# A change to a kernel

A Trainium2 kernel in raw Bass. Each change is traced through the code before it is run; then its result is given, and at the end why.

## The inputs

The reference program's inputs, by name, type and shape:

~~~text
x: float32 [3125, 128]
src: int32 [103125]
dst: int32 [103125]
edge_attr_16: float32 [103125, 16]
edge_weight: float32 [103125]
L0_gnn_W_enc: float32 [128, 128]
L0_gnn_b_enc: float32 [128]
L0_gnn_bn_gamma: float32 [128]
L0_gnn_bn_beta: float32 [128]
L0_gnn_bn_mean: float32 [128]
L0_gnn_bn_var: float32 [128]
L0_gnn_W1: float32 [128, 128]
L0_gnn_b1: float32 [128]
L0_gnn_W2: float32 [128, 128]
L0_gnn_b2: float32 [128]
L1_gnn_W_neigh: float32 [128, 128]
L1_gnn_W_self: float32 [128, 128]
L1_gnn_b_self: float32 [128]
L2_gnn_weights: float32 [5, 128, 128]
L2_gnn_biases: float32 [5, 128]
L2_gnn_edge_ws: float32 [5, 128, 16]
L2_gnn_edge_bs: float32 [5, 128]
L3_gnn_W: float32 [128, 128]
L3_gnn_edge_w: float32 [16, 128]
L3_gnn_b: float32 [128]
~~~

## The kernel

This version passes the check below. Parts that the changes do not touch are left out, as marked.

~~~python
from contextlib import ExitStack
import concourse.bass as bass
from concourse import mybir
import numpy as np
F32 = mybir.dt.float32
BF16 = mybir.dt.bfloat16
FP8 = mybir.dt.float8e4
I32 = mybir.dt.int32
ALU = mybir.AluOpType
ACT = mybir.ActivationFunctionType
AX = mybir.AxisListType
P = 128
N = 3125
NT = -(-N // P)
NP = NT * P
NLAST = N - (NT - 1) * P
E = 103125
EC = E // P
ET = EC + 1
ELAST = E - P * EC
EK = 16
EPS = 1e-5
SLOTS = 64
ROWS = E // SLOTS + 2
PAIRS = (NT + 1) // 2
COLS = PAIRS * P
CB = 8
CA_WEIGHT = 2
CG = 16
CLAST = -(-NLAST // (2 * CG)) * 2 * CG
NGRP = ((PAIRS - 1) * P + CLAST) // CG
NBAT = NGRP * CG // CB
U = 8
NU = -(-ET // U)
ELU = E - (NU - 1) * U * P
WIN = 76
UB = 15
USTEP = 31
WOFF = 22
CH = 4
CHUNKS = [(c, min(CH, NT - c)) for c in range(0, NT, CH)]
GROUPS = [slice(a, b) for a, b in ((0, 1), (1, 3), (3, 7), (7, 13), (13, 19), (19, NT))]
NSG = len(GROUPS)
PK = EK + 2
GT = 5
NG = NT // GT
DUMP = NP
LN_STAGES = (2, 3, 8)
NONE, WEIGHT, ATTR, PROD = range(4)
def quick_constants():
    c = np.zeros((P, 4 * P + 1 + 2 * NT), np.float32)
    c[:, 0:P] = np.eye(P)
    c[:, P:2 * P] = 1.0
    c[:, 2 * P:3 * P] = np.arange(P)[None, :]
    c[:, 3 * P:4 * P] = np.triu(np.ones((P, P)), 1)
    c[:, 4 * P] = np.arange(P)
    c[:, 4 * P + 1:] = -5.0
    c[0:SLOTS, 4 * P + 1:4 * P + 1 + NT] = np.arange(NT)
    c[SLOTS:, 4 * P + 1 + NT:] = np.arange(NT)
    base = np.zeros((1, NU * U), np.float32)
    base[0] = np.repeat(USTEP * np.arange(NU) - WOFF, U)
    return {"c_quick": c, "c_base": base}
def dense_items():
    out = []
    for st, who in (("enc", "act"), ("gcn1", "act"), ("gcn2", "dve"), ("self", "dve")):
        out += [(st, c, w, who) for c, w in CHUNKS]
    out += [("neigh", 2 * q, min(2, NT - 2 * q), "dve") for q in range(PAIRS)]
    for l in range(5):
        out += [(f"edge{l}", c, w, "act" if l < 4 else "dve") for c, w in CHUNKS]
    out += [("last", c, w, "act") for c, w in CHUNKS]
    return out
def quick_program(nc, a, out, verdict, sems):
    with ExitStack() as ctx:
        def sb(name, shape, dt=F32):
            return ctx.enter_context(nc.sbuf_tensor("quick_" + name, shape, dt))
        def sem(name):
            return sems.enter_context(nc.semaphore("quick_" + name))
# ... lines 78 to 80 left out
        ident, ones, iota, below = (const[:, i * P:(i + 1) * P] for i in range(4))
        A8 = sb("A8", [P, NT, NP], FP8)
        X = sb("X", [P, NT, P])
        T = sb("T", [P, NT, P])
        T3 = sb("T3", [P, NT, 3, P], BF16)
        PTc = sb("PTc", [P, 2, CH * P])
        W = sb("W", [P, 11, P])
        WEDGE = sb("WEDGE", [EK + 3, 5, P])
# ... lines 89 to 110 left out
        RAW = work[:, 0:2 * NT * P].bitcast(I32).rearrange("p (j s) -> p j s", j=NT)
        RAW_W = work[:, 0:2 * NT * P].rearrange("p (j s) -> p j s", j=NT)[:, :, 2 * SLOTS:4 * SLOTS]
# ... lines 113 to 115 left out
        WRAW = big[:, 3800:4056].rearrange("p (b f) -> p b f", b=2)
        EWR = big[:, 4056:4136].rearrange("p (l k) -> p l k", l=5)
# ... lines 118 to 141 left out
        bias = big[0:1, 11800:11800 + 4 * P].rearrange("p (r f) -> p r f", r=4)
# ... lines 143 to 146 left out
        AW = big[:, :].rearrange("p (b j c) -> p b j c", b=4, j=NT)
        T3B = big[:, NP:NP + 3 * NT * P // 2].bitcast(BF16).rearrange("p (j k f) -> p j k f", j=NT, k=3)
        AUG = big[0:EK + 3, 0:NP]
# ... lines 150 to 152 left out
        G = big[:, 2 * NP:2 * NP + 3 * U * P].rearrange("p (b t f) -> p b t f", b=3, t=U)
        EWB = big[:, 3 * NP:3 * NP + U * P].rearrange("p (t f) -> p t f", t=U)
# ... lines 155 to 157 left out
        ps = ctx.enter_context(nc.psum_tensor("quick_ps", [P, 8, 512], F32))
        psb = ps[:, :, :].rearrange("p b c -> p (b c)").bitcast(BF16).rearrange("p (b c) -> p b c", b=8)
        rows_d = nc.dram_tensor("quick_rows", [ROWS, 4 * SLOTS], I32).ap()
        low_d = nc.dram_tensor("quick_low", [1, NU * U * P], BF16).ap()
        roots_d = nc.dram_tensor("quick_roots", [3, NP], F32).ap()
        table_d = nc.dram_tensor("quick_table", [NP, P], F32).ap()
        wlist_d = nc.dram_tensor("quick_wlist", [P, 5, COLS], BF16).ap()
        loaded = sem("loaded")
# ... lines 166 to 168 left out
        pos_in = sem("pos_in")
        dst_in = sem("dst_in")
        pos_ready = sem("pos_ready")
        pos_turned = sem("pos_turned")
        turned_taken = sem("turned_taken")
        hist_ready = sem("hist_ready")
        hist_used = sem("hist_used")
        row_counted = sem("row_counted")
        ptr_ready = sem("ptr_ready")
        ptr_go = sem("ptr_go")
        w_turned = sem("w_turned")
        root_asked = sem("root_asked")
        root_done = sem("root_done")
        dve_done = sem("dve_done")
        rows_ready = sem("rows_ready")
        lists_in = sem("lists_in")
        flat_ready = sem("flat_ready")
        turn_ready = sem("turn_ready")
        turn_taken = sem("turn_taken")
# ... lines 188 to 218 left out
        z_free_act = sem("z_free_act")
# ... lines 220 to 250 left out
        items = dense_items()
        NI = len(items)
        first_item, item_count, place = {}, {}, []
# ... lines 254 to 258 left out
        def z_taken(k):
            who = items[k][3]
            return {"act": z_free_act, "dve": z_free_dve}[who], sum(i[3] == who for i in items[:k + 1])
        def before(k):
            return max((i for i in range(k) if slot[i] == slot[k]), default=None)
        STAGES = list(first_item)
        SPLITS = ["gcn1", "gcn2", "edge0"]
        SOURCE = {"gcn1": "enc", "gcn2": "gcn1", "edge0": "neigh"}
        def p_bank(k):
            return ps[:, slot[k], :]
        def z_bank(k):
            return ps[:, 2 + slot[k], :]
        def parts_of(st):
            return T3B if st in ("edge1", "edge3") else T3
        def columns(k):
            _, c, w, _ = items[k]
            return w * P if c + w < NT else (w - 1) * P + NLAST
        def chunk_base(l):
            return 3 * NSG + (l - 1) * len(CHUNKS)
        def tiles_done_act(st):
            return sum(item_count[s] for s in STAGES[:STAGES.index(st) + 1] if items[first_item[s]][3] == "act")
        LOADED = [0]
        block = ctx.enter_context(nc.Block())
        @block.sync
        def _(sp):
            def load(dst, src, arrived=loaded):
                LOADED[0] += arrived is loaded
                return sp.dma_start(dst, src).then_inc(arrived, 16)
            load(const[:, :], a["c_quick"], pos_in)
            load(base[:, :], a["c_base"].broadcast_to([P, NU * U]), pos_in)
# ... lines 289 to 334 left out
            def low_load(u, r):
                sp.dma_start(low_in[:, r, :], low_d[0:1, bass.ds(u * (U * P), U * P)].broadcast_to([P, U * P])
                             ).then_inc(low_got[r], 16)
# ... lines 338 to 351 left out
            sp.dma_start(roots_d[2:3, :].rearrange("o (j p) -> p (o j)", p=P), deg[:, DIS2, :],
                         allow_slow_non_contiguous=True).then_inc(row_in, 16)
            sp.wait_ge(p_ready, first_item["gcn2"] + item_count["gcn2"])
            sp.dma_start(wlists[:, :, :], wlist_d[:, :, :]).then_inc(wl_in, 16)
            sp.wait_ge(p_ready, first_item["neigh"] + item_count["neigh"])
            sp.wait_ge(row_in, 32)
            sp.dma_start(AUG[EK + 1:EK + 3, :], roots_d[1:3, :]).then_inc(aug_rows, 16)
            sp.dma_start(b3_row, a["L3_gnn_b"].rearrange("(o d) -> o d", o=1).broadcast_to([P, P])).then_inc(aug_rows, 16)
            ea_d = a["edge_attr_16"]
            def unit(u, r, taken):
                sp.wait_ge(ea_taken, taken)
                sp.dma_start(ea_u[:, r, :, :], ea_d[bass.ds(u * (U * P), U * P), :].rearrange(
                    "(p t) k -> p t k", p=P)).then_inc(ea_in[r], 16)
            def all_units(base):
                with sp.Fori(0, NU // 3) as i:
                    for r in range(3):
                        unit(i * 3 + r, r, i * 3 + (r + 1 + base))
                unit(NU - 2, 0, NU - 2 + 1 + base)
                sp.wait_ge(ea_taken, NU + base)
                first, full = (NU - 1) * U * P, ELU // U
                sp.dma_start(ea_u[0:full, 1, :, :], ea_d[first:first + full * U, :].rearrange(
                    "(p t) k -> p t k", t=U)).then_inc(ea_in[1], 16)
                sp.dma_start(ea_u[full:full + 1, 1, 0:ELU - full * U, :], ea_d[first + full * U:E, :].rearrange(
                    "(p t) k -> p t k", p=1)).then_inc(ea_in[1], 16)
# ... lines 376 to 391 left out
        def wide(ap, n):
            return ap.unsqueeze(2).broadcast_to([ap.shape[0], ap.shape[1], n])
        def windows():
            step, over = USTEP * UB, WIN - USTEP
            copies, adds = [], []
            for b in range(-(-NU // UB)):
                lo = over if b else WOFF
                hi = min(step + over, NP - (step * b - WOFF))
                copies.append((b, lo, hi, step * b - WOFF + lo))
                if b:
                    adds.append((b, 0, over, step * b - WOFF))
            return copies, adds
        @block.gpsimd
        def _(pool):
            def gather(r, out_of, table, arrived):
                pool.sem_inc(scr, 1)
                for t in range(U):
                    pool.indirect_dma_start(out=out_of(r, t), out_offset=None, in_=table[:, :],
                                            in_offset=bass.IndirectOffsetOnAxis(ap=idx[:, r, t:t + 1], axis=0)
                                            ).then_inc(arrived[r], 16)
            pool.wait_ge(rows_ready, 1)
            pool.wait_ge(table_in, 8 * 16)
            for j in range(NT):
                pool.indirect_dma_start(out=RAW[:, j, :], out_offset=None, in_=rows_d[:, :],
                                        in_offset=bass.IndirectOffsetOnAxis(ap=row_i[:, 1, j:j + 1], axis=0)
                                        ).then_inc(lists_in, 16)
            pool.wait_ge(xw_out, 16 * item_count["last"])
            def rows_of(r, k):
                pool.wait_ge(gathered_used, k)
                pool.wait_ge(idx_ready, k)
                gather(r, lambda r, t: G[:, r, t, :], table_d, rows_got)
# ... lines 423 to 428 left out
        def _(v):
            n = [0]
            def link(ins, wait=True):
                n[0] += 1
                ins.then_inc(dve_done, 1)
                if wait:
                    v.wait_ge(dve_done, n[0])
# ... lines 436 to 456 left out
            def units_of(ap, half):
                return ap.rearrange("p (u t) -> p t u", t=U)[:, 4 * half:4 * half + 4, :]
            def turned(a_i, half):
                return ps[:, 4 + 2 * a_i + half, :].rearrange("p (t u) -> p t u", t=4)[:, :, 0:NU]
# ... lines 461 to 465 left out
            v.sem_inc(turned_taken, 1)
            def window_of(to, u):
                return tt(to, iota[:, 0:WIN].unsqueeze(1).broadcast_to([P, U, WIN]),
                          wide(rel_e[:, bass.ds(u * U, U)], WIN), ALU.is_equal)
            def hist_unit(u, r, k):
                v.wait_ge(hist_used, k)
                window_of(hist_hot[:, r, :, :], u).then_inc(hist_ready, 1)
# ... lines 473 to 489 left out
            link(v.tensor_reduce(flags[:, 0:1], not_less[:, :], AX.X, ALU.max), False)
            v.wait_ge(loaded, LOADED[0] * 16)
            link(v.tensor_copy(iota_b[:, :], iota), False)
            link(v.tensor_copy(ident_b[:, :], ident))
# ... lines 494 to 525 left out
            v.wait_ge(root_done, 1)
            link(v.tensor_copy(deg[:, SQ, :], root[:, 1, 0:NT]), False)
            link(v.reciprocal(deg[:, DIS, :], root[:, 1, 0:NT]), False)
            link(v.reciprocal(bn[:, 0, :], root_bn[:, 1, :]))
            link(tt(bn[:, 1, :], bn[:, 0, :], rows[:, 0, :], ALU.mult))
            link(tt(bn[:, 2, :], bn[:, 1, :], rows[:, 2, :], ALU.mult))
            link(tt(bn[:, 2, :], rows[:, 1, :], bn[:, 2, :], ALU.subtract))
            v.sem_inc(rows_ready, 1)
            v.sem_inc(sq_out, 1)
            v.wait_ge(z_free_act, tiles_done_act("enc"))
            link(tt(T[:, :, :], T[:, :, :], bn[:, 1:2, :].broadcast_to([P, NT, P]), ALU.mult))
            link(tt(T[:, :, :], T[:, :, :], bn[:, 2:3, :].broadcast_to([P, NT, P]), ALU.add))
            link(tt(T[:, :, :], T[:, :, :], wide(deg[:, DIS, :], P), ALU.mult))
            v.sem_inc(x_ready, 1)
            spread = iota.unsqueeze(1).broadcast_to([P, NT, P])
            link(tt(M1, spread, wide(offs[:, 4, :], P), ALU.is_ge), False)
            link(tt(M2, spread, wide(offs[:, 5, :], P), ALU.is_lt))
            link(tt(M1, M1, M2, ALU.mult))
            v.wait_ge(lists_in, NT * 16)
# ... lines 545 to 562 left out
            def low_hot(b, m, lists, n_c):
                return tt(hot_low[:, b, 0:n_c * P].rearrange("p (c l) -> p c l", c=n_c),
                          iota_b[:, :].unsqueeze(1).broadcast_to([P, n_c, P]),
                          wide(lists[:, 0, bass.ds(m, n_c)], P), ALU.is_equal)
            def high_hot(b, m, lists):
                return tt(hot_high[:, b, 0, :].rearrange("p (c j) -> p c j", c=CB),
                          iota_b[:, 0:NT].unsqueeze(1).broadcast_to([P, CB, NT]),
                          wide(lists[:, 1, bass.ds(m, CB)], NT), ALU.is_equal)
# ... lines 571 to 575 left out
            def pair_hots(b, m):
                def same(k, n):
                    return lists[:, k, bass.ds(m, CB)].unsqueeze(1).broadcast_to([P, n, CB])
                tt(hot_low[:, b, :].rearrange("p (l c) -> p l c", c=CB), iota_low8, same(0, P), ALU.is_equal)
                return tt(hot_high[:, b, 0:2, :].rearrange("p a (j c) -> p (a j) c", c=CB), iota_pair8, same(1, 2 * NT),
                          ALU.is_equal)
# ... lines 582 to 593 left out
            def split(st):
                base = SPLITS.index(st) * NSG
                def rest(g):
                    v.wait_ge(hi_ready, base + g + 1)
                    sl = GROUPS[g]
                    tt(T[:, sl, :], T[:, sl, :], T3[:, sl, 0, :], ALU.subtract).then_inc(r_ready, 1)
                def last(g):
                    v.wait_ge(mid_ready, base + g + 1)
                    sl = GROUPS[g]
                    tt(T3[:, sl, 2, :], T[:, sl, :], T3[:, sl, 1, :], ALU.subtract).then_inc(t3_ready, 1)
# ... lines 604 to 621 left out
            def low_unit(u):
                v.wait_ge(low_got[u % 4], 16 * (u // 4 + 1))
                if u > 1:
                    v.wait_ge(looked, u - 1)
                ts(hot_low[:, u % 2, :], low_in[:, u % 4, :], own_row, None, ALU.is_equal).then_inc(low_made, 1)
            def high_pair(b):
                w = min(2 * U, NU * U - 2 * U * b)
                link(tt(hot_high[:, b % 2, 0:2, :].rearrange("p a (c j) -> p (a c) j", j=NT)[:, 0:w, :],
                        iota_b[:, 0:NT].unsqueeze(1).broadcast_to([P, w, NT]),
                        wide(high_e[:, 2 * U * b:2 * U * b + w], NT), ALU.is_equal), False)
                return n[0]
            made = [0]
            def look_pair(b):
                w = min(2 * U, NU * U - 2 * U * b)
                for u in range(2 * b + 2, min(2 * b + 4, NU)):
                    low_unit(u)
                v.wait_ge(looked, min(2 * b + 2, NU))
                v.wait_ge(dve_done, made[0])
                link(tt(picked[:, 0:w, :], ps[:, 4 + b % 4, 0:w * NT].rearrange("p (c j) -> p c j", j=NT),
# ... lines 641 to 647 left out
            def stats_of(c, w):
                for i in range(w):
                    ins = v.bn_stats(stats[:, c + i, :], X[:, c + i, :])
                link(ins)
                for i in range(w):
                    ins = v.bn_aggr(mv[:, c + i, :], stats[:, c + i, :])
                link(ins, False)
            roots = [2]
            def norm(out_t):
                v.wait_ge(dve_done, n[0])
                link(ts(root[:, 0, 0:NT], mv[:, :, 1], EPS, None, ALU.add))
                v.sem_inc(root_asked, 1)
                roots[0] += 1
                v.wait_ge(root_done, roots[0])
                link(v.reciprocal(sd[:, 0, :], root[:, 1, 0:NT]))
                for j in range(NT):
                    ins = ts(out_t[:, j, :], X[:, j, :], mv[:, j, 0:1], sd[:, 0, j:j + 1], ALU.subtract, ALU.mult)
                link(ins)
            split("gcn1")
            def row_max(j):
                v.wait_ge(sums_in, j + 1)
                if j:
                    v.wait_ge(max_free, j)
                one = scratch[:, 0, :] if j == 0 else most[:, :]
                tt(most[:, :], one, scratch[:, j % 2, :], ALU.max).then_inc(max_free, 1)
# ... lines 673 to 730 left out
            def windows_of_unit(u, r):
                return window_of(hot_d[:, r, :, :], u)
            def attr_unit(u, r, k, got_n):
                v.wait_ge(ea_in[r], got_n)
                v.wait_ge(unit_used, k)
                tt(eas[:, r, :, 0:EK], ea_u[:, r, :, :], wide(dis_e[:, bass.ds(u * U, U)], EK), ALU.mult).then_inc(ea_taken, 1)
                v.tensor_copy(eas[:, r, :, EK], dis_e[:, bass.ds(u * U, U)])
                windows_of_unit(u, r).then_inc(eas_ready, 1)
# ... lines 739 to 752 left out
            def chunk_rest(l, m):
                c, w = CHUNKS[m]
                v.wait_ge(hi_ready, chunk_base(l) + m + 1)
                tt(T[:, c:c + w, :], T[:, c:c + w, :], parts_of(f"edge{l}")[:, c:c + w, 0, :], ALU.subtract).then_inc(r_ready, 1)
            def chunk_last(l, m):
                c, w = CHUNKS[m]
                v.wait_ge(mid_ready, chunk_base(l) + m + 1)
                to = parts_of(f"edge{l}")
                tt(to[:, c:c + w, 2, :], T[:, c:c + w, :], to[:, c:c + w, 1, :], ALU.subtract).then_inc(t3_ready, 1)
            for l in range(1, 5):
                for m in range(len(CHUNKS)):
# ... lines 764 to 784 left out
            def product_unit(u, r, k, k2, got_n, more=True):
                v.wait_ge(gathered_used, k)
                windows_of_unit(u, r).then_inc(hotd_ready, 1)
                v.wait_ge(rows_got[r], got_n)
                if more:
                    v.tensor_copy(idx[:, r, :], src_e[:, bass.ds((u + 3) * U, U)]).then_inc(idx_ready, 1)
                for h in range(2):
                    v.wait_ge(e_ready, k2 + h)
                    sl = G[:, r, 4 * h:4 * h + 4, :]
                    tt(sl, sl, ps[:, 7, :].rearrange("p (t f) -> p t f", t=4), ALU.mult).then_inc(msg_ready, 1)
                    if h == 0:
                        v.sem_inc(ea_taken, 1)
# ... lines 797 to 816 left out
        def _(act):
            def root_of():
                roots[0] += 1
                act.wait_ge(root_asked, roots[0])
                if roots[0] == 1:
                    act.activation(root_bn[:, 1, :], root_bn[:, 0, :], ACT.Sqrt)
                act.activation(root[:, 1, :], root[:, 0, :], ACT.Sqrt).then_inc(root_done, 1)
            def move(k):
                act.wait_ge(p_ready, k + 1)
                if before(k) is not None:
                    act.wait_ge(z_ready, before(k) + 1)
                w = items[k][2] * P
                act.copy(PTc[:, slot[k], 0:w], p_bank(k)[:, 0:w]).then_inc(pt_ready, 1)
            def take(k):
                st, c, w, _ = items[k]
                act.wait_ge(z_ready, k + 1)
                scale = {"gcn1": DISSQ}.get(st, DIS2SQ)
                if st in ("enc", "last"):
                    ins = act.activation(T[:, c:c + w, :].rearrange("p t f -> p (t f)"), z_bank(k)[:, 0:w * P],
                                         ACT.Relu if st == "enc" else ACT.Copy)
                    ins.then_inc(z_free_act, 1)
                else:
                    for i in range(w):
                        ins = act.activation(T[:, c + i, :], z_bank(k)[:, i * P:(i + 1) * P], ACT.Relu,
                                             scale=deg[:, scale, c + i:c + i + 1])
                    ins.then_inc(z_free_act, 1)
            def stage(st, extra=None):
                ks = range(first_item[st], first_item[st] + item_count[st])
                for k in ks:
                    move(k)
                    if items[k][3] == "act" and k > ks[0]:
                        take(k - 1)
                    if extra:
                        extra(k - ks[0])
                if items[ks[-1]][3] == "act":
                    take(ks[-1])
            def split(st):
# ... lines 854 to 860 left out
                else:
                    act.wait_ge(*z_taken(first_item[src_st] + item_count[src_st] - 1))
                for g in range(NSG):
                    sl = GROUPS[g]
                    act.copy(T3[:, sl, 0, :], T[:, sl, :]).then_inc(hi_ready, 1)
                    if g:
                        mid(base, g - 1)
                mid(base, NSG - 1)
            def mid(base, g):
                sl = GROUPS[g]
                act.wait_ge(r_ready, base + g + 1)
                act.copy(T3[:, sl, 1, :], T[:, sl, :]).then_inc(mid_ready, 1)
            roots = [0]
            act.sem_inc(grp_free, 2)
            root_of()
            stage("enc")
            act.wait_ge(low_row_out, 16)
            for m in range(10):
                k, half = m // 2, m % 2
                w = (8 if half == 0 else PAIRS - 8) * P
                act.wait_ge(turn_ready, m + 1)
                to = lists[:, k, half * 8 * P:half * 8 * P + w]
                act.copy(to, psb[:, 4 + m % 4, 0:w]).then_inc(turn_taken, 1)
            def from_group(g, out_a, out_b):
                for h, to in enumerate((out_a, out_b)):
                    ins = act.copy(to, ps[:, 4 + 2 * g + h, 0:CG * NT].rearrange("p (c j) -> p j c", c=CG))
                ins.then_inc(grp_free, 1)
            def minus_lows(lists, ca):
                theirs = lists[:, 0, :].rearrange("p (m c) -> p m c", c=CB)[:, :, CB - ca:CB]
                lows[0] += 1
                act.activation(minus_low[:, 0:ca * COLS // CB].rearrange("p (m c) -> p m c", c=ca), theirs, ACT.Copy,
                               scale=-1.0).then_inc(lows_ready, 1)
                act.wait_ge(lows_ready, lows[0])
            def low_hots(k, b, m, ca):
                act.wait_ge(hot_used, k + 1)
                act.wait_ge(low_ready, k + 1)
                for c in range(ca):
                    ins = act.activation(squares[:, c * P:(c + 1) * P], iota_b[:, :], ACT.Square,
                                         bias=minus_low[:, bass.ds(m * ca + c, 1)])
                ins.then_inc(squared, 1)
                act.wait_ge(squared, k + 1)
                act.activation(hot_low[:, b, (CB - ca) * P:], squares[:, 0:ca * P], ACT.Relu, bias=ones[:, 0:1],
                               scale=-1.0).then_inc(low_ready, 1)
# ... lines 904 to 906 left out
            for m in range(NBAT):
# ... lines 908 to 910 left out
                act.activation(A8[:, :, 2 * q * P:(2 * q + n_h) * P].rearrange("p j (h c) -> p h j c", h=n_h)[:, :, :, c:c + CB],
                               ps[:, 4 + m % 4, 0:CB * 2 * NT].rearrange("p (c h j) -> p h j c", c=CB, h=2)[:, 0:n_h, :, :],
                               ACT.Copy, saturate=False).then_inc(pair_free, 1)
            split("gcn1")
            def row_copies(i):
                for j in range(5 * i, min(5 * i + 5, NT)):
                    act.wait_ge(adj_ready, NT)
                    if j >= 2:
                        act.wait_ge(max_free, j - 1)
                    act.activation(scratch[:, j % 2, :], A8[:, j, :], ACT.Copy,
                                   accum_out=deg[:, DEG_OUT1, j:j + 1]).then_inc(sums_in, 1)
# ... lines 922 to 932 left out
            def sums_out(q, par, w):
                act.wait_ge(p_ready, q + (k0 + 1))
                act.wait_ge(z_ready, q + (k0 - 1))
                act.copy(PTc[:, par, 0:w * P], p_bank(k0 + par)[:, 0:w * P]).then_inc(pt_ready, 1)
            def pair_out(q, par, follow, last=False):
                n_g = CLAST // CG if last else P // CG
                for g in range(n_g):
                    if follow and g == n_g - 1:
                        sums_out(q - 1, 1 - par, 2)
                    if not (last and g == n_g - 1):
                        for b in range(2):
                            m = q * (P // CB) + (2 * g + 2 + b)
                            low_hots(m, b, m, CA_WEIGHT)
                    act.wait_ge(hot_used, q * (P // CB) + (2 * g + 2 + 2))
                    from_group(g % 2, AW[:, 2 * par, :, g * CG:(g + 1) * CG], AW[:, 2 * par + 1, :, g * CG:(g + 1) * CG])
# ... lines 948 to 958 left out
            def chunk_first(l, m):
                c, w = CHUNKS[m]
                act.wait_ge(*z_taken(first_item[f"edge{l - 1}"] + m))
                act.copy(parts_of(f"edge{l}")[:, c:c + w, 0, :], T[:, c:c + w, :]).then_inc(hi_ready, 1)
            def chunk_mid(l, m):
                c, w = CHUNKS[m]
                act.wait_ge(r_ready, chunk_base(l) + m + 1)
                act.copy(parts_of(f"edge{l}")[:, c:c + w, 1, :], T[:, c:c + w, :]).then_inc(mid_ready, 1)
            split("edge0")
            n_c = len(CHUNKS)
# ... lines 969 to 987 left out
            def turn_unit(r, k):
                act.wait_ge(et_ready, k)
                act.copy(ea_t[:, r, :], ps[:, 7, 0:P]).then_inc(et_in, 1)
            with act.Fori(0, NU // 3) as i:
                for r in range(3):
# ... lines 993 to 997 left out
        def _(pe):
# ... lines 999 to 1004 left out
            def zero_bank(b):
                return mm(ps[:, b, :], zero_b[0:1, 0:P], zero_b[0:1, :], start=True, stop=False, skip_group_check=True)
            def by_bank(unit):
                for b in range(-(-NU // UB)):
                    m = min(UB, NU - b * UB)
                    with pe.Fori(0, m // 3) as i:
                        for r in range(3):
                            unit(b, i * (3 * USTEP) + r * USTEP, r, i * 3 + (b * UB + r), i)
                    for r in range(m % 3):
                        unit(b, (m // 3 * 3 + r) * USTEP, r, b * UB + m // 3 * 3 + r, None)
# ... lines 1015 to 1021 left out
            pe.wait_ge(turned_taken, 1)
            for b in range(7):
                zero_bank(b)
            def hist_unit(b, col, r, u, _):
                pe.wait_ge(hist_ready, u + 1)
                for t in range(U):
                    ins = mm(ps[0:1, b, bass.ds(col, WIN)], ones_b[:, :], hist_hot[:, r, t, :],
                             start=False, stop=False, skip_group_check=True)
                ins.then_inc(hist_used, 1)
            by_bank(hist_unit)
            pe.wait_ge(row_counted, 1)
            for j in range(NT):
                ins = mm(ps[:, 4, j:j + 1], count_row[:, j * P:(j + 1) * P], ones[0:1, 0:1], start=True, stop=True)
            ins.then_inc(ptr_ready, 1)
            pe.wait_ge(loaded, LOADED[0] * 16)
            pe.transpose(ps[:, 5, 0:P], WRAW[:, 0, :], ident)
            pe.transpose(ps[:, 5, P:2 * P], WRAW[:, 1, :], ident)
            for l in range(5):
                ins = pe.transpose(ps[0:EK, 6 + l // 4, (l % 4) * P:(l % 4 + 1) * P], EWR[:, l, :], ident)
            ins.then_inc(w_turned, 1)
            pe.wait_ge(ptr_go, 1)
            mm(ps[:, 4, 32:32 + NT], below, deg[:, DEG_IN, :], start=True, stop=True)
            mm(ps[:, 4, 64:64 + NT], ones, deg[:, DEG_IN, :], start=True, stop=True).then_inc(ptr_ready, 1)
            def product(k):
                st, c, w, _ = items[k]
                pe.wait_ge(pt_ready, k + 1)
                if before(k) is not None:
                    pe.wait_ge(*z_taken(before(k)))
                if st == "edge0" and place[k] == 0:
                    pe.wait_ge(aug_rows, 32)
                for i in range(w):
                    to = z_bank(k)[:, i * P:(i + 1) * P]
                    rows_in = PTc[:, slot[k], i * P:(i + 1) * P]
                    nodes = slice((c + i) * P, (c + i + 1) * P)
                    wi = {"enc": 0, "gcn1": 1, "gcn2": 2, "neigh": 3, "self": 10, "last": 9}.get(st)
                    if wi is None:
                        wi = 4 + int(st[4:])
                    alone = st in ("neigh", "last")
                    ins = mm(to, rows_in, W[:, wi, :], start=True, stop=alone)
                    if st in ("enc", "self"):
                        ins = mm(to, ones[0:1, :], bias[:, 0 if st == "enc" else 3, :], start=False, stop=True)
                    elif st in ("gcn1", "gcn2"):
                        ins = mm(to, sq_row[:, nodes], bias[:, wi, :], start=False, stop=True)
                    elif not alone:
                        ins = mm(to, AUG[:, nodes], WEDGE[:, wi - 4, :], start=False, stop=True)
                ins.then_inc(z_ready, 1)
            def buffers_free(k):
                if before(k) is not None:
                    pe.wait_ge(pt_ready, before(k) + 1)
            def turn(k, src):
                _, c, w, _ = items[k]
                buffers_free(k)
                for i in range(w):
                    ins = pe.transpose(p_bank(k)[:, i * P:(i + 1) * P], src[:, c + i, :], ident)
                ins.then_inc(p_ready, 1)
            def look_up(u):
                if u == 0:
                    pe.wait_ge(table_made, 1)
                pe.wait_ge(low_made, u + 1)
                pe.wait_ge(look_taken, u // 2 + 1)
                for t in range(U):
                    at = (u % 2 * U + t) * NT
                    ins = mm(ps[:, 4 + u // 2 % 4, at:at + NT], hot_low[:, u % 2, t * P:(t + 1) * P], deg_b[:, :],
                             start=True, stop=True)
                ins.then_inc(looked, 1)
            def spread(k, looks=None, owed=None):
# ... lines 1088 to 1090 left out
                for j in range(NT):
                    if place[k] == 0 and st in SPLITS:
                        for g, tiles in enumerate(GROUPS):
                            if tiles.start == j:
                                pe.wait_ge(t3_ready, SPLITS.index(st) * NSG + g + 1)
                    elif place[k] == 0:
                        for m, (first, _) in enumerate(CHUNKS):
# ... lines 1098 to 1105 left out
                        look_up(looks[j - 2])
                ins.then_inc(p_ready, 1)
            def stage(st, fill):
                ks = range(first_item[st], first_item[st] + item_count[st])
                for k in ks:
                    fill(k)
                    if k > ks[0]:
                        product(k - 1)
                product(ks[-1])
            stage("enc", lambda k: turn(k, X))
            for m in range(10):
                k, half = m // 2, m % 2
                if m in (0, 4):
                    pe.wait_ge(flat_ready, 1 + m // 4)
                if m >= 4:
                    pe.wait_ge(turn_taken, m - 3)
                for q in range(8 * half, min(8 * half + 8, PAIRS)):
                    ins = pe.transpose(psb[:, 4 + m % 4, (q % 8) * P:(q % 8 + 1) * P],
                                       flat[:, k, 2 * q:2 * q + 2, :].rearrange("p j s -> p (j s)"), ident_b[:, :])
# ... lines 1125 to 1140 left out
            def pair_batch(r, k):
                pe.wait_ge(pair_free, k)
                pe.wait_ge(pair_hot, k)
                low = hot_low[:, r % 2, :].rearrange("p (l c) -> p c l", c=CB)
                high = hot_high[:, r % 2, 0:2, :].rearrange("p a (j c) -> p c (a j)", c=CB)
                for c in range(CB):
                    ins = mm(ps[:, 4 + r, c * 2 * NT:(c + 1) * 2 * NT], low[:, c, :], high[:, c, :], start=True, stop=True)
                ins.then_inc(pair_used, 1)
# ... lines 1149 to 1154 left out
            def spread_and_look(k):
                c = place[k] - 1
                spread(k, range(20 * c, NU if c == 4 else 20 * c + 20) if 0 <= c < 5 else None)
# ... lines 1158 to 1161 left out
            k0 = first_item["neigh"]
            def neigh(par, w, js):
                for j in js:
                    for i in range(w):
                        ins = mm(p_bank(k0 + par)[:, i * P:(i + 1) * P], T[:, j, :], AW[:, 2 * par + i, j, :],
                                 start=False, stop=False, skip_group_check=True)
                return ins
            def neigh_start(q, par, last=False):
                pe.wait_ge(grp_free, NGRP + 2 if last else q * (P // CG) + (P // CG + 2))
                pe.wait_ge(pt_ready, q + (k0 - 1))
                zero_bank(par)
            def neigh_product(q, par, w):
                pe.wait_ge(pt_ready, q + (k0 + 1))
                pe.wait_ge(z_free_dve, q + (z_taken(k0 - 1)[1] - 1))
                for i in range(w):
                    ins = mm(z_bank(k0 + par)[:, i * P:(i + 1) * P], PTc[:, par, i * P:(i + 1) * P], W[:, 3, :],
                             start=True, stop=True)
                ins.then_inc(z_ready, 1)
# ... lines 1180 to 1202 left out
            neigh_start(PAIRS - 1, 0, last=True)
            neigh(0, w_last, range(NT)).then_inc(p_ready, 1)
            neigh_product(PAIRS - 1, 0, w_last)
            pe.wait_ge(x_ready, 3)
# ... lines 1207 to 1209 left out
            def attr_unit(b, col, r, u, _):
                pe.wait_ge(eas_ready, u + 1)
                for t in range(U):
                    ins = mm(ps[0:EK + 1, b, bass.ds(col, WIN)], eas[:, r, t, :], hot_d[:, r, t, :],
                             start=False, stop=False, skip_group_check=True)
                ins.then_inc(unit_used, 1)
# ... lines 1216 to 1228 left out
            pe.wait_ge(flag_go, 1)
            mm(ps[0:1, 4, 0:1], sd[:, 1, 0:1], ones[:, 0:1], start=True, stop=True).then_inc(flag_mm, 1)
            pe.wait_ge(flag_ready, 1)
            pe.wait_ge(*z_taken(NI - 1))
# ... lines 1233 to 1236 left out
            def product_unit(b, col, r, u, i):
                if i is None:
                    pe.wait_ge(ea_in[r], per_ring[r] + (16 * (u // 3) + 16 if u < NU - 1 else 16 * (u // 3) + 32))
                else:
                    pe.wait_ge(ea_in[r], i * 16 + (per_ring[r] + 16 + 16 * (b * UB // 3)))
                pe.wait_ge(msg_ready, u * 2 + 1)
                pe.transpose(ps[:, 7, 0:P], ea_u[:, r, :, :].rearrange("p t k -> p (t k)"), ident).then_inc(et_ready, 1)
                pe.wait_ge(et_in, u + 1)
                for h in range(2):
# ... lines 1246 to 1263 left out
def steps():
    out = [("turn", "X", "PT"), ("dense", 0)]
    for st, kind, scale, loop in ((1, NONE, "dis", True), (2, NONE, "dis", True)):
        out += [("sum", kind, scale, loop), ("turn", "AG", "PT"), ("dense", st)]
    out += [("turn", "X", "XT"), ("sum", WEIGHT, "inv", False), ("turn", "AG", "PT")]
    out += [("sum", ATTR, "dis2", False), ("turn", "AG", "AUG"), ("dense", 3)]
    for st in range(4, 9):
        out += [("sum", NONE, "dis2", True), ("turn", "AG", "PT"), ("dense", st)]
    out += [("turn", "X", "PT"), ("dense", 9), ("sum", PROD, None, False), ("final",)]
    return out
# ... lines 1274 to 1286 left out
def general_program(nc, a, out, verdict, sems):
    with ExitStack() as ctx:
        def sb(name, shape, dt=F32):
            return ctx.enter_context(nc.sbuf_tensor(name, shape, dt))
        def sem(name):
            return sems.enter_context(nc.semaphore(name))
        const = sb("const", [P, 4 * P + 1])
        ident, ones, iota, tril = (const[:, i * P:(i + 1) * P] for i in range(4))
        dump_row = const[:, 4 * P:4 * P + 1]
        sels = sb("sels", [PK, 4, P])
        X = sb("X", [P, NT, P])
        T = sb("T", [P, NT, P])
        AG = sb("AG", [P, NT, P])
        Y = sb("Y", [P, NT, P])
        PT = sb("PT", [P, NP])
        XT = sb("XT", [P, NP])
        AUG = sb("AUG", [P, NP])
        W = sb("W", [P, 11, P])
        WRAW = sb("WRAW", [P, 2, P])
        EWR = sb("EWR", [P, 5, EK])
        WEDGE = sb("WEDGE", [EK + 1, 5, P])
        bias = sb("bias", [1, 10, P])
# ... lines 1309 to 1326 left out
        before = sb("before", [P, P])
# ... lines 1328 to 1340 left out
        z = ctx.enter_context(nc.psum_tensor("z", [P, 2, 2 * 512], F32))
        ps_hist = ctx.enter_context(nc.psum_tensor("ps_hist", [P, 512], F32))
        ps_row = ctx.enter_context(nc.psum_tensor("ps_row", [P, 512], F32))
        ps_mul = ctx.enter_context(nc.psum_tensor("ps_mul", [P, 512], F32))
        ps_sum = ctx.enter_context(nc.psum_tensor("ps_sum", [P, 512], F32))
        table = nc.dram_tensor("table", [NP, P], F32).ap()
        sums = nc.dram_tensor("sums", [NP + P, P], F32).ap()
        loaded = sem("loaded")
# ... lines 1349 to 1352 left out
        z_free_act = sem("z_free_act")
# ... lines 1354 to 1389 left out
        def free_count(k):
            return sum(f == fills[k] for f in fills[:k + 1])
        z_free = {"act": z_free_act, "dve": z_free_dve}
        def tile(k, i):
            return z[:, k % 2, i * P:(i + 1) * P]
        def region(k):
            return z[:, k % 2, 0:GT * P]
# ... lines 1397 to 1406 left out
        N_LOADS = []
        def wanted(engine):
            return engine.value_load(verdict[0:1, 0:1], min_val=0, max_val=1)
        @block.sync
        def _(sp):
            with sp.If(wanted(sp) == 1):
                def load(dst, src, s=loaded):
                    sp.dma_start(dst, src).then_inc(s, 16)
                    if s is loaded:
                        N_LOADS.append(1)
# ... lines 1417 to 1442 left out
                for s in order:
                    if s[0] == "sum":
# ... lines 1445 to 1451 left out
                        if k:
                            sp.wait_ge(ag_ready, k)
                            sp.wait_ge(z_free_act, ag_turned[k - 1])
                        sp.dma_start(AG[:, :, :], sums[0:NP, :].rearrange("(j p) f -> p j f", p=P)).then_inc(summed, 16)
                        k += 1
# ... lines 1457 to 1487 left out
        TD = 12
        @block.vector
        def _(v):
            with v.If(wanted(v) == 1):
                n = [0]
                def link(ins, wait=True):
                    n[0] += 1
                    ins.then_inc(dve_done, 1)
                    if wait:
                        v.wait_ge(dve_done, n[0])
# ... lines 1498 to 1504 left out
                link(v.memset(pay_col[:, EK + 1:PK], 1.0))
                v.wait_ge(loaded, 16 * len(N_LOADS))
                link(v.tensor_copy(iota_b[:, :], iota))
                link(v.tensor_copy(dst_f[:, :], dst_i[:, :]))
# ... lines 1509 to 1545 left out
                def scale_of(name):
                    return {"dis": 2, "dis2": 3, "inv": 4}[name]
                def each_node(kind):
                    return deg[:, scale_of(kind), :].unsqueeze(2).broadcast_to([P, NT, P])
                def norm(k0, out):
                    for g in range(NG):
                        v.wait_ge(z_ready, k0 + g + 1)
                        sl = slice(g * GT, (g + 1) * GT)
                        link(v.tensor_tensor(Y[:, sl, :], region(k0 + g).rearrange("p (t f) -> p t f", t=GT),
                                             X[:, sl, :], ALU.add))
                        v.sem_inc(z_free_dve, 1)
                    norm_rows(out)
# ... lines 1558 to 1579 left out
                for s in order:
                    if s[0] == "turn":
                        z_k += NG
                    elif s[0] == "dense":
# ... lines 1584 to 1593 left out
                        else:
                            v.wait_ge(z_free_act, free_count(z_k + NG - 1))
                            if s[1] == 0:
                                link(v.tensor_tensor(T[:, :, :], T[:, :, :], bn[:, 2:3, :].broadcast_to([P, NT, P]), ALU.mult))
# ... lines 1598 to 1601 left out
                    elif s[0] == "sum":
# ... lines 1603 to 1610 left out
                        with v.Fori(0, ET) as t:
                            def done(i):
                                v.wait_ge(dve_done, t * TD + (base + i))
# ... lines 1614 to 1618 left out
                            done(4)
                            v.tensor_scalar(diag[:, :], ident, row_f[:, 0:1], None, ALU.mult).then_inc(dve_done, 1)
                            done(5)
                            v.sem_inc(cols_ready, 1)
# ... lines 1623 to 1629 left out
                            done(7)
                            v.tensor_scalar(n_before[:, :], n_before[:, :], 1.0, None, ALU.min).then_inc(dve_done, 1)
                            v.tensor_tensor(to_dump[:, :], dump_row, row_f[:, :], ALU.subtract).then_inc(dve_done, 1)
                            done(9)
# ... lines 1634 to 1660 left out
        def _(act):
            with act.If(wanted(act) == 1):
# ... lines 1663 to 1666 left out
                for s in order:
                    if s[0] == "turn":
                        to = {"PT": PT, "XT": XT, "AUG": AUG}[s[2]]
                        for g in range(NG):
                            act.wait_ge(z_ready, z_k + g + 1)
                            act.copy(to[:, g * GT * P:(g + 1) * GT * P], region(z_k + g)).then_inc(z_free_act, 1)
                        z_k += NG
                    elif s[0] == "dense":
# ... lines 1675 to 1679 left out
                        else:
# ... lines 1681 to 1683 left out
                            for g in range(NG):
                                act.wait_ge(z_ready, z_k + g + 1)
                                for i in range(GT):
                                    j = g * GT + i
                                    scale = 1.0 if st in (0, 9) else deg[:, 2 if st < 3 else 3, j:j + 1]
                                    ins = act.activation(T[:, j, :], tile(z_k + g, i), ACT.Copy if st == 9 else ACT.Relu, scale=scale)
                                ins.then_inc(z_free_act, 1)
                        z_k += NG
                    elif s[0] == "sum":
# ... lines 1693 to 1699 left out
        def _(pe):
            with pe.If(wanted(pe) == 1):
                pe.sem_inc(hot_used, 2)
                pe.wait_ge(loaded, 16 * len(N_LOADS))
                for h in range(2):
                    pe.matmul(ps_hist[:, 0:NT], zeros[:, :], zeros[:, 0:NT], start=True, stop=False, skip_group_check=True)
# ... lines 1706 to 1713 left out
                pe.transpose(z[:, 0, 0:P], WRAW[:, 0, :], ident)
                pe.transpose(z[:, 0, P:2 * P], WRAW[:, 1, :], ident).then_inc(z_ready, 1)
                for i in range(5):
                    ins = pe.transpose(z[0:EK, 1, i * P:(i + 1) * P], EWR[:, i, :], ident)
# ... lines 1718 to 1721 left out
                for s in order:
# ... lines 1723 to 1736 left out
                    elif s[0] == "dense":
                        st = s[1]
                        pe.wait_ge(z_free_act, turned)
                        if st in LN_STAGES:
                            x_n += 1
# ... lines 1742 to 1755 left out
                    elif s[0] == "sum":
                        first = k * ET
                        with pe.Fori(0, ET) as t:
                            pe.wait_ge(cols_ready, t + (first + 1))
                            pe.matmul(ps_row[:, 0:P], ones, diag[:, :], start=True, stop=True).then_inc(pe_row, 1)
                            pe.transpose(ps_mul[0:PK, 256:256 + P], pay_col[:, :], ident).then_inc(pe_pay, 1)
                            pe.wait_ge(pay_ready, t + (first + 1))
                            pe.matmul(ps_mul[:, 0:P], pay_t[:, :], sels[:, s[1], :], start=True, stop=True).then_inc(pe_mul, 1)
# ... lines 1764 to 1767 left out
def build(nc, a, out):
    with ExitStack() as sems:
        verdict = sems.enter_context(nc.sbuf_tensor("verdict", [1, 1], I32))
        quick_program(nc, a, out, verdict, sems)
        general_program(nc, a, out, verdict, sems)
def host_arrays():
    c_general, c_sel = general_constants()
    return {"c_general": c_general, "c_sel": c_sel, **quick_constants()}
_OUT = "out_0_dram"
def kernel(**inputs):
    import concourse.bacc as bacc
    from concourse.bass_utils import run_bass_kernel_spmd
    nc = bacc.Bacc("TRN2", target_bir_lowering=False, num_devices=1)
    arrays, args = {}, {}
    for name, a in {**inputs, **host_arrays()}.items():
        a = np.ascontiguousarray(a)
        arrays[f"in_{name}_dram"] = a
        args[name] = nc.dram_tensor(f"in_{name}_dram", a.shape, mybir.dt.from_np(a.dtype), kind="ExternalInput").ap()
    out = nc.dram_tensor(_OUT, (N, P), F32, kind="ExternalOutput").ap()
    build(nc, args, out)
    return run_bass_kernel_spmd(nc, [arrays], core_ids=[0]).results[0][_OUT]
~~~

## The check

Each version is built for the chip and then run in the instruction-level simulator with its race detector on. The run must end, and the outputs must be finite and agree with the reference within bounds. A version can fail by a data race, a semaphore race, a deadlock, NaN or inf, wrong values, a read of memory that it has not written, or a refusal by the build. The simulator fills memory that was never written with NaN and refuses most reads of bytes that still belong to an earlier tile.

## Change 1, to the kernel above

~~~diff
--- before.py
+++ after.py
@@ -39,6 +39,7 @@
 WOFF = 22
 CH = 4
 CHUNKS = [(c, min(CH, NT - c)) for c in range(0, NT, CH)]
+ENC_STEPS = [(c, min(2, NT - c)) for c in range(0, NT, 2)]
 GROUPS = [slice(a, b) for a, b in ((0, 1), (1, 3), (3, 7), (7, 13), (13, 19), (19, NT))]
 NSG = len(GROUPS)
 PK = EK + 2
@@ -62,7 +63,7 @@
     return {"c_quick": c, "c_base": base}
 def dense_items():
     out = []
-    for st, who in (("enc", "act"), ("gcn1", "act"), ("gcn2", "dve"), ("self", "dve")):
+    for st, who in (("gcn1", "act"), ("gcn2", "dve"), ("self", "dve")):
         out += [(st, c, w, who) for c, w in CHUNKS]
     out += [("neigh", 2 * q, min(2, NT - 2 * q), "dve") for q in range(PAIRS)]
     for l in range(5):
@@ -175,6 +176,10 @@
         hist_used = sem("hist_used")
         row_counted = sem("row_counted")
         ptr_ready = sem("ptr_ready")
+        enc_turned = sem("enc_turned")
+        enc_moved = sem("enc_moved")
+        enc_made = sem("enc_made")
+        enc_taken = sem("enc_taken")
         ptr_go = sem("ptr_go")
         w_turned = sem("w_turned")
         root_asked = sem("root_asked")
@@ -275,8 +280,6 @@
             return w * P if c + w < NT else (w - 1) * P + NLAST
         def chunk_base(l):
             return 3 * NSG + (l - 1) * len(CHUNKS)
-        def tiles_done_act(st):
-            return sum(item_count[s] for s in STAGES[:STAGES.index(st) + 1] if items[first_item[s]][3] == "act")
         LOADED = [0]
         block = ctx.enter_context(nc.Block())
         @block.sync
@@ -532,7 +535,7 @@
             link(tt(bn[:, 2, :], rows[:, 1, :], bn[:, 2, :], ALU.subtract))
             v.sem_inc(rows_ready, 1)
             v.sem_inc(sq_out, 1)
-            v.wait_ge(z_free_act, tiles_done_act("enc"))
+            v.wait_ge(enc_taken, len(ENC_STEPS))
             link(tt(T[:, :, :], T[:, :, :], bn[:, 1:2, :].broadcast_to([P, NT, P]), ALU.mult))
             link(tt(T[:, :, :], T[:, :, :], bn[:, 2:3, :].broadcast_to([P, NT, P]), ALU.add))
             link(tt(T[:, :, :], T[:, :, :], wide(deg[:, DIS, :], P), ALU.mult))
@@ -831,10 +834,9 @@
                 st, c, w, _ = items[k]
                 act.wait_ge(z_ready, k + 1)
                 scale = {"gcn1": DISSQ}.get(st, DIS2SQ)
-                if st in ("enc", "last"):
-                    ins = act.activation(T[:, c:c + w, :].rearrange("p t f -> p (t f)"), z_bank(k)[:, 0:w * P],
-                                         ACT.Relu if st == "enc" else ACT.Copy)
-                    ins.then_inc(z_free_act, 1)
+                if st == "last":
+                    act.activation(T[:, c:c + w, :].rearrange("p t f -> p (t f)"), z_bank(k)[:, 0:w * P],
+                                   ACT.Copy).then_inc(z_free_act, 1)
                 else:
                     for i in range(w):
                         ins = act.activation(T[:, c + i, :], z_bank(k)[:, i * P:(i + 1) * P], ACT.Relu,
@@ -872,8 +874,23 @@
                 act.copy(T3[:, sl, 1, :], T[:, sl, :]).then_inc(mid_ready, 1)
             roots = [0]
             act.sem_inc(grp_free, 2)
+            def enc_move(m):
+                w = ENC_STEPS[m][1] * P
+                act.wait_ge(enc_turned, m + 1)
+                if m > 1:
+                    act.wait_ge(enc_made, m - 1)
+                act.copy(PTc[:, m % 2, 0:w], ps[:, 7, 0:w]).then_inc(enc_moved, 1)
+            def enc_take(m):
+                c, w = ENC_STEPS[m]
+                act.wait_ge(enc_made, m + 1)
+                act.activation(T[:, c:c + w, :].rearrange("p t f -> p (t f)"), ps[:, 7, 2 * P:(2 + w) * P],
+                               ACT.Relu).then_inc(enc_taken, 1)
+            for m in range(len(ENC_STEPS)):
+                enc_move(m)
+                if m:
+                    enc_take(m - 1)
+            enc_take(len(ENC_STEPS) - 1)
             root_of()
-            stage("enc")
             act.wait_ge(low_row_out, 16)
             for m in range(10):
                 k, half = m // 2, m % 2
@@ -1028,12 +1045,33 @@
                     ins = mm(ps[0:1, b, bass.ds(col, WIN)], ones_b[:, :], hist_hot[:, r, t, :],
                              start=False, stop=False, skip_group_check=True)
                 ins.then_inc(hist_used, 1)
-            by_bank(hist_unit)
+            def enc_turn(m):
+                c, w = ENC_STEPS[m]
+                pe.wait_ge(enc_moved, m) if m else pe.wait_ge(loaded, LOADED[0] * 16)
+                for i in range(w):
+                    ins = pe.transpose(ps[:, 7, i * P:(i + 1) * P], X[:, c + i, :], ident)
+                ins.then_inc(enc_turned, 1)
+            def enc_product(m):
+                pe.wait_ge(enc_moved, m + 1)
+                if m:
+                    pe.wait_ge(enc_taken, m)
+                for i in range(ENC_STEPS[m][1]):
+                    to = ps[:, 7, (2 + i) * P:(3 + i) * P]
+                    mm(to, PTc[:, m % 2, i * P:(i + 1) * P], W[:, 0, :], start=True, stop=False)
+                    ins = mm(to, ones[0:1, :], bias[:, 0, :], start=False, stop=True)
+                ins.then_inc(enc_made, 1)
+            for u in range(NU):
+                hist_unit(u // UB, u % UB * USTEP, u % 3, u, None)
+                m, off = divmod(u - 13, 7)
+                if off == 0 and 0 <= m < len(ENC_STEPS):
+                    enc_turn(m)
+                    if m:
+                        enc_product(m - 1)
+            enc_product(len(ENC_STEPS) - 1)
             pe.wait_ge(row_counted, 1)
             for j in range(NT):
                 ins = mm(ps[:, 4, j:j + 1], count_row[:, j * P:(j + 1) * P], ones[0:1, 0:1], start=True, stop=True)
             ins.then_inc(ptr_ready, 1)
-            pe.wait_ge(loaded, LOADED[0] * 16)
             pe.transpose(ps[:, 5, 0:P], WRAW[:, 0, :], ident)
             pe.transpose(ps[:, 5, P:2 * P], WRAW[:, 1, :], ident)
             for l in range(5):
@@ -1053,13 +1091,13 @@
                     to = z_bank(k)[:, i * P:(i + 1) * P]
                     rows_in = PTc[:, slot[k], i * P:(i + 1) * P]
                     nodes = slice((c + i) * P, (c + i + 1) * P)
-                    wi = {"enc": 0, "gcn1": 1, "gcn2": 2, "neigh": 3, "self": 10, "last": 9}.get(st)
+                    wi = {"gcn1": 1, "gcn2": 2, "neigh": 3, "self": 10, "last": 9}.get(st)
                     if wi is None:
                         wi = 4 + int(st[4:])
                     alone = st in ("neigh", "last")
                     ins = mm(to, rows_in, W[:, wi, :], start=True, stop=alone)
-                    if st in ("enc", "self"):
-                        ins = mm(to, ones[0:1, :], bias[:, 0 if st == "enc" else 3, :], start=False, stop=True)
+                    if st == "self":
+                        ins = mm(to, ones[0:1, :], bias[:, 3, :], start=False, stop=True)
                     elif st in ("gcn1", "gcn2"):
                         ins = mm(to, sq_row[:, nodes], bias[:, wi, :], start=False, stop=True)
                     elif not alone:
@@ -1112,7 +1150,6 @@
                     if k > ks[0]:
                         product(k - 1)
                 product(ks[-1])
-            stage("enc", lambda k: turn(k, X))
             for m in range(10):
                 k, half = m // 2, m % 2
                 if m in (0, 4):
~~~

### Trace

1. Hunks in order.
- `ENC_STEPS`: NT = 25, so 13 steps, (0,2) to (24,1).
- `dense_items` loses "enc": 7 items go, and every item index falls by 7.
- Four semaphores are added: `enc_turned`, `enc_moved`, `enc_made`, `enc_taken`.
- `tiles_done_act` is removed; the vector wait becomes `enc_taken` >= 13.
- ACT `take` keeps only "last" in its Copy branch.
- ACT gets `enc_move` (reads `ps[:, 7, 0:w]`, writes `PTc[:, m % 2]`) and `enc_take` (reads `ps[:, 7, 2 * P:...]`, writes T). These run before `root_of()`; `stage("enc")` is gone.
- PE gets `enc_turn` (writes bank 7, columns 0:256) and `enc_product` (writes bank 7, columns 256:512), interleaved with a flat histogram loop. The `loaded` wait moves into `enc_turn(0)`.
- `product` loses its "enc" cases, and PE's `stage("enc", ...)` goes.

2. Does the flat histogram loop match `by_bank(hist_unit)`? ET = 806, NU = 101, and there are ceil(101/15) = 7 banks. The old unit u used bank u // 15, column (u % 15)·31 and ring r. UB = 15 is a multiple of 3, so r equals u % 3. For u = 0 both give bank 0, column 0, ring 0. For u = 52 both give bank 3, column 217, ring 1. For u = 100 both give bank 6, column 310, ring 1. The last window ends at 386, and the largest, column 434 + 76 = 510, fits in 512. `hist_ready` u+1 is unchanged. The histogram occupies banks 0 to 6, so bank 7 is outside it.

3. Does every encoder step get issued? `divmod(u - 13, 7)` has remainder 0 at u = 13, 20, ..., 97, giving m = 0 to 12. For u = 6, m = -1 and the test refuses it. Products 0 to 11 follow turns 1 to 12, and product 12 comes after the loop. That makes 13 increments on each semaphore, which agrees with `v.wait_ge(enc_taken, len(ENC_STEPS))`.

4. Are the operands present? `enc_turn(0)` executes `pe.wait_ge(loaded, LOADED[0] * 16)`, so PE has waited for the counted loads before it reads X, `W[:, 0, :]` and `bias`. The load list is left out in part. `bias` lies in `big` at 11800:12312. Whether an unseen write overlaps it there during the histogram cannot be settled from these lines. PE also carries its wait past the WRAW and EWR transposes, so dropping the later `loaded` wait loses nothing.

5. Can the three engines block each other? ACT's first waiting instruction is now `enc_turned` >= 1, which PE gives at u = 13. PE needs `hist_ready` 14 (vector) and `loaded` (sync). At u = 20 PE waits `enc_moved` >= 1; ACT's move(0) gives it. Product 0 waits `enc_moved` >= 1 and that is met. Turn 2 waits `enc_moved` >= 2; ACT's move(1) needs only turn 1. Product 1 waits `enc_taken` >= 1; ACT issues take(0) after move(1), and it needs product 0. ACT's move(2) waits `enc_made` >= 1. At the end, product 12 needs move 12 and take 11; both are issued before take 12. ACT then reaches `root_of()`. Nothing on the printed encoder path waits for a root, so no cycle shows.

6. PTc reuse: move(m) overwrites the half read by product m-2. `act.wait_ge(enc_made, m - 1)` counts products 0 to m-2. For m = 2 that is product 0, and for m = 12 it is product 10. This access is ordered.

7. Transpose columns of bank 7: turn(m) overwrites what move(m-1) read, and it waits `enc_moved` >= m. Product columns: product(m) overwrites what take(m-1) read, and it waits `enc_taken` >= m. By address both halves are guarded. The `start=True` of a turn or product clears has-written bits across bank 7, but each product and its bias matmul are adjacent in PE order, so no open accumulation is broken.

8. Is bank 7 guarded as a bank? At m = 1 PE issues turn(1), which increments `enc_turned` to 2, and directly after it product(0). Product 0 waits `enc_moved` >= 1, already met by move(0), and has no `enc_taken` wait. ACT on seeing `enc_turned` >= 2 starts move(1), for which m > 1 is false, and reads `ps[:, 7, 0:256]`. Product 0 meanwhile writes `ps[:, 7, 256:512]`. Neither waits for the other: product 0 needs only move 0, move 1 needs only turn 1.

9. Middle trip, m = 6. After turn(6), product(5) waits `enc_moved` >= 6 (move 5) and `enc_taken` >= 5 (take 4). ACT's move(6) waits `enc_turned` >= 7 and `enc_made` >= 5 (product 4). Product 5 and move 6 are again unordered. At m = 12, product(11) and move(12) are the same pair. A further pair: product(m-1) ends, and ACT's take(m-1) reads columns 256:512 of bank 7. PE's turn(m+1) needs only `enc_moved` >= m+1, which move(m) gives before take(m-1) runs, so take(m-1) and turn(m+1) are also unordered, although seven histogram units usually separate them.

10. Do disjoint columns excuse this? The Trainium skill's PSUM page says the hardware neither arbitrates nor stalls when two engines touch one bank and quadrant together, that disjoint columns still collide, and that guarding must be by bank and quadrant. All accesses here span 128 partitions, so all four quadrants are shared. The simultaneous start is the natural schedule: PE goes from turn to product without a pause while the same turn's completion releases the ACT copy.

11. Bank 7 later: the list transposes use `psb[:, 4 + m % 4]`, so bank 7 at m = 3. PE waits `flat_ready` first. The vector engine's `enc_taken` >= 13 wait stands earlier in its program; the `flat_ready` increment is in omitted lines.

12. Renumbering: 7 items are removed, so `k0` goes from 28 to 21 and its parity flips. `neigh_start` uses `zero_bank(par)` while `neigh` writes `p_bank(k0 + par)`, which is `slot[k0 + par]`. Agreement requires `slot[k0]` = 0. If `slot` were k % 2, the zeroed bank and the summed bank would part and the sums would be wrong. The definition is in omitted lines, so this stays an open risk and is not a finding. It is also met far later than step 8.

13. Weighing: the histogram mapping, counts, PTc reuse and progress all close. The unordered ACT read and PE write of bank 7 exist in every trip from m = 1 and overlap on an ordinary schedule. They are met during the histogram, before any consequence of renumbering. The forecast is a PSUM bank conflict, reported as a data race, first between product(0) and move(1).

Verdict before the run: it fails with a data race (chance of passing: 17 in 100).

### Result

The version failed with a data race.

~~~text
PsumBankConflict: PSUM bank conflict (core 0): Activation READ(quick_ps) and the earlier PE WRITE(quick_ps) both use PSUM bank 7, partitions 0-31, and nothing orders them: the earlier instruction is PE instruction #198 and engine Activation is only synchronized with PE instructions through #195.
Prior Instruction I-5910 :  PE Matmult out=[dt.float32@quick_ps_set+3968:[[4096, 128], [1, 128]]] in=[dt.float32@quick_W_set:[[1408, 128], [1, 128]], dt.float32@quick_PTc_set+128:[[1024, 128], [1, 128]]] start_tensor_calc=True stop_tensor_calc=False tile_size=(128, 128) tile_position=(0, 0) 
Current Instruction I-3452 : ACT TensorCopy wait:S[quick_enc_turned]>=2 out=[dt.float32@quick_PTc_set+512:[[1024, 128], [1, 256]]] in=[dt.float32@quick_ps_set+3584:[[4096, 128], [1, 256]]]  update:S[quick_enc_moved]++1
~~~

## Trying a fix

Step 8 found it: PE #198 is product(0) into bank 7 from column 384; Activation, synchronized only through #195, is move(1). A repair must serialise whole-bank use, including turn against take and, unnoticed there, the EWR transpose `l == 4`. Step 12's slot risk is mended too.

~~~diff
--- before.py
+++ after.py
@@ -888,7 +888,5 @@
             for m in range(len(ENC_STEPS)):
                 enc_move(m)
-                if m:
-                    enc_take(m - 1)
-            enc_take(len(ENC_STEPS) - 1)
+                enc_take(m)
             root_of()
             act.wait_ge(low_row_out, 16)
@@ -951,5 +949,5 @@
                 act.wait_ge(p_ready, q + (k0 + 1))
                 act.wait_ge(z_ready, q + (k0 - 1))
-                act.copy(PTc[:, par, 0:w * P], p_bank(k0 + par)[:, 0:w * P]).then_inc(pt_ready, 1)
+                act.copy(PTc[:, slot[k0 + par], 0:w * P], p_bank(k0 + par)[:, 0:w * P]).then_inc(pt_ready, 1)
             def pair_out(q, par, follow, last=False):
                 n_g = CLAST // CG if last else P // CG
@@ -1048,5 +1046,5 @@
             def enc_turn(m):
                 c, w = ENC_STEPS[m]
-                pe.wait_ge(enc_moved, m) if m else pe.wait_ge(loaded, LOADED[0] * 16)
+                pe.wait_ge(enc_taken, m) if m else pe.wait_ge(loaded, LOADED[0] * 16)
                 for i in range(w):
                     ins = pe.transpose(ps[:, 7, i * P:(i + 1) * P], X[:, c + i, :], ident)
@@ -1066,7 +1064,7 @@
                 if off == 0 and 0 <= m < len(ENC_STEPS):
                     enc_turn(m)
-                    if m:
-                        enc_product(m - 1)
-            enc_product(len(ENC_STEPS) - 1)
+                if off == 3 and 0 <= m < len(ENC_STEPS):
+                    enc_product(m)
+            pe.wait_ge(enc_taken, len(ENC_STEPS))
             pe.wait_ge(row_counted, 1)
             for j in range(NT):
@@ -1207,10 +1205,10 @@
                 pe.wait_ge(grp_free, NGRP + 2 if last else q * (P // CG) + (P // CG + 2))
                 pe.wait_ge(pt_ready, q + (k0 - 1))
-                zero_bank(par)
+                zero_bank(slot[k0 + par])
             def neigh_product(q, par, w):
                 pe.wait_ge(pt_ready, q + (k0 + 1))
                 pe.wait_ge(z_free_dve, q + (z_taken(k0 - 1)[1] - 1))
                 for i in range(w):
-                    ins = mm(z_bank(k0 + par)[:, i * P:(i + 1) * P], PTc[:, par, i * P:(i + 1) * P], W[:, 3, :],
+                    ins = mm(z_bank(k0 + par)[:, i * P:(i + 1) * P], PTc[:, slot[k0 + par], i * P:(i + 1) * P], W[:, 3, :],
                              start=True, stop=True)
                 ins.then_inc(z_ready, 1)
~~~

Bank 7 now passes in one chain: turn, move, product, take, next turn. Product 12 falls at u = 100, the last unit, and the final wait protects the `EWR` transpose. The neighbour edits change nothing if `slot[k0 + par]` equals `par`, and realign bank and buffer otherwise. Left-out lines with a fixed parity, or an early user of T or `big`, remain the main risks; the serial chain has no cycle. Chance of passing: 77 in 100.

The patched version passed the check.

The pass confirms that handing bank 7 over as a whole closes the race in the simulator; the patched version was not run on a chip. The patch cures the fault and gives up the lead of `enc_turn(m)` over `enc_take(m - 1)`. The three `slot[k0 + par]` edits guess at left-out lines and no run tested them alone; nor was the wait before the `EWR` transposes tested alone.

## Why change 1 failed

The rule is the one step 10 takes from the Trainium skill's PSUM page: order is owed per bank and quadrant. Before the change, turns went to `p_bank` and products to `z_bank`, two banks past it, so a product never shared a bank with the copy of the next turn. Within each bank, `buffers_free` made PE wait for `pt_ready`, and `product` waited for `z_taken`. A chip would be harmed whenever the two overlap: the run ends with status 1004 and the reader mostly gets wrong data. The failing version was not run on a chip.

The trace in hindsight. The forecast of the trace was right. Step 8 decided it, and step 10 supplied the bank rule. Step 9's second pair, take(m-1) against turn(m+1), is real in the code, not run alone, and gone in the patched version. Step 11 missed a nearer user of bank 7: `ps[0:EK, 6 + l // 4, ...]` gives bank 7 at l = 4. On the printed lines only `row_counted`, raised in left-out lines, stands between it and the last `enc_take`, so a conflict there is likely. The patched version waits for ACT first. Step 12's doubt about `slot` stays open for the failing version: the patched one keeps the renumbering, but indexes by `slot` where `par` stood. Steps 4 and 11 rested partly on left-out lines.

To carry over. When a change brings accesses of two engines into one PSUM bank and the same 32-partition quadrant, check that every such pair is ordered, reads as well as writes, whatever the columns. Include the next user of the bank after the loop.
